# A change to a kernel

A Trainium2 kernel in raw Bass for eight cores. Each change is traced through the code before it is run; then its result is given, and at the end why.

## The inputs

From the reference program:

~~~python
kernel_name = 'mk_seq_preln_d2_jaxref_1024_0c33b2'
~~~

The reference program's inputs, by name, type and shape, before any split over the cores:

~~~text
L0_attn_x: float32 [8, 2048, 1024]
L0_attn_Wqkv: float32 [3072, 1024]
L0_attn_bqkv: float32 [3072]
L0_attn_Wo: float32 [1024, 1024]
L0_attn_bo: float32 [1024]
L0_ffn_W1: float32 [4096, 1024]
L0_ffn_b1: float32 [4096]
L0_ffn_W2: float32 [1024, 4096]
L0_ffn_b2: float32 [1024]
L1_attn_Wq: float32 [1024, 256]
L1_attn_Wk: float32 [1024, 256]
L1_attn_Wv: float32 [1024, 1024]
L1_attn_Wo: float32 [1024, 1024]
L1_ffn_w_gate: int32 [3072, 1024]
L1_ffn_w_up: int32 [3072, 1024]
L1_ffn_w_down: int32 [1024, 3072]
~~~

## The kernel

This version passes the check below. Parts that the changes do not touch are left out, as marked.

~~~python
import itertools
import math
from contextlib import ExitStack
import numpy as np
import concourse.bass as bass
import concourse.mybir as mybir
from concourse.bass_utils import run_bass_kernel_spmd
F32 = mybir.dt.float32
BF16 = mybir.dt.bfloat16
I32 = mybir.dt.int32
AF = mybir.ActivationFunctionType
AL = mybir.AluOpType
AX = mybir.AxisListType
D = 1024
NFC = 8
# ... lines 16 to 30 left out
def host_prepare(inputs):
# ... lines 32 to 43 left out
    H["wo0"] = _tile_km(np.asarray(inputs["L0_attn_Wo"], f32).T)
# ... lines 45 to 50 left out
    for p in range(8):
        for aa in range(2):
            at = (p // 4) * 128 + 32 * ((p % 4) // 2 + 2 * aa) + 16 * (p % 2)
            cols[at:at + 16] = (2 * p + aa) * 16 + np.arange(16)
# ... lines 55 to 67 left out
def build_program(T=2048):
    NT = T // 512
    NTT = T // 128
# ... lines 71 to 74 left out
    NKT = T // 128
# ... lines 76 to 79 left out
    NB = 8 * NT
    nc = bass.Bass("TRN2", target_bir_lowering=False)
    st = ExitStack()
    dram = {"x": nc.dram_tensor("x", [128, NFC * T], F32, kind="ExternalInput").ap()}
    for nm, shp, dt in [
        ("wq0", [8, 128, 1024], F32), ("wk0", [8, 128, 1024], F32), ("wv0", [128, 8 * 1024], F32),
        ("bq0", [128, 8], F32), ("bk0", [128, 8], F32), ("bv0", [128, 8], F32),
        ("wo0", [128, 8 * 1024], F32), ("bo0", [128, 8], F32),
# ... lines 88 to 93 left out
    ]:
        dram[nm] = nc.dram_tensor(nm, shp, dt, kind="ExternalInput").ap()
    dram["out"] = nc.dram_tensor("out", [128, NFC * T], F32, kind="ExternalOutput").ap()
    dram["w1b"] = nc.dram_tensor("w1b", [NFC, 128, FF], BF16, kind="Internal").ap()
    dram["w2b"] = nc.dram_tensor("w2b", [NK0, 128, D], BF16, kind="Internal").ap()
    dram["den"] = nc.dram_tensor("den", [NB, 1024], F32, kind="Internal").ap()
    dram["rden"] = nc.dram_tensor("rden", [NB, 1024], F32, kind="Internal").ap()
    def sem(name):
        return st.enter_context(nc.semaphore(name))
# ... lines 103 to 130 left out
    X = sbuf("X", [128, NFC * T], F32)
    xo = nc.sbuf_base - 4 * NFC * T
    def at(name, cols, dt, off):
        return nc.alloc_sbuf_tensor_at(name, [128, cols], dt, offset=xo + off)
# ... lines 135 to 142 stand in the diff
    TU = [at(f"TU{i}", 1024, F32, R_TU + 4096 * i) for i in range(3)]
    RB = [at(f"RB{i}", 512, F32, R_RB + 2048 * i) for i in range(2)]
    WSL = [at(f"WSL{i}", 1024, F32, R_WSL + 4096 * i) for i in range(3)]
# ... lines 146 to 149 left out
    WQP = [at(f"WQP{i}", 1024, BF16, R_WP + 2048 * i) for i in range(2)]
    WKP = [at(f"WKP{i}", 1024, BF16, R_WP + 4096 + 2048 * i) for i in range(2)]
    WV = [at(f"WV{i}", 8 * 512, BF16, R_WV + 8192 * i) for i in range(2)]
    WO0 = at("WO0", 8 * 1024, BF16, R_WV)
    XB = [at(f"XB{i}", NFC * 512, BF16, R_Y + i * 8192) for i in range(NT)]
# ... lines 155 to 160 left out
    XL = [at(f"XL{i}", NFC * 512, BF16, R_XL + 8192 * i) for i in range(NT)]
# ... lines 162 to 172 left out
    VW = NTT * 1040
    V1 = at("V1", VW, BF16, R_Y)
    K1 = at("K1", 2 * T, BF16, R_TU)
    Q1 = [at(f"Q1{i}", 4 * 512, BF16, R_TU + 8192 + 4096 * i) for i in range(NT)]
    Y1 = [at(f"Y1{i}", 8 * 512, BF16, (R_XL, R_XL + 8192, R_WP, R_WP + 8192)[i]) for i in range(NT)]
# ... lines 178 to 187 left out
    HH = [at(f"HH{i}", 1024, BF16, 2048 * i + (R_Y if i < 16 else R_TU - 32768 if i < 20
                                              else R_WV + 8192 - 40960)) for i in range(NK1)]
    WGS = [at(f"WGS{i}", NFC * 512, BF16, (R_TU + 12288, R_TU + 20480)[i]) for i in range(2)]
# ... lines 191 to 197 stand in the diff
        return XLN0[:, c * T + t0: c * T + t0 + n]
    d_b = sem("d_b")
    d_bv = sem("d_bv")
    d_x = [sem(f"d_x{i}") for i in range(NT)]
    d_wqk = [sem("d_wqk0"), sem("d_wqk1")]
    d_wv = [sem("d_wv0"), sem("d_wv1")]
# ... lines 204 to 221 left out
    def ev_q(e, dst, px, pr):
        return e.tensor_scalar(dst, px, 0.125, BQ8[:, pr:pr + 1], AL.mult, AL.add)
    def ev_k(e, dst, px, pr):
        return e.tensor_scalar_add(dst, px, BK[:, pr:pr + 1])
    def ev_v(tt, hf):
        return v5[:, tt, 4 * hf:4 * hf + 4, 0:3:2, :]
    def bound(e):
        e.drain()
        e.reduce_max(NRED[:, 8:9], NRED[:, 0:4], axis=AX.X)
        e.reduce_max(NRED[:, 9:10], NRED[:, 4:8], axis=AX.X)
# ... lines 232 to 235 left out
    def load_pair(e, pr):
        e.dma_start(WKP[pr % 2][:, :], dram["wk0"][pr]).then_inc(d_wqk[pr % 2], 16)
        e.dma_start(WQP[pr % 2][:, :], dram["wq0"][pr]).then_inc(d_wqk[pr % 2], 16)
    def load_v(e, hf):
        e.dma_start(WV[hf].rearrange("p (c f) -> p c f", f=512),
                    dram["wv0"].rearrange("p (c f) -> p c f", f=1024)[:, :, hf * 512:(hf + 1) * 512]
                    ).then_inc(d_wv[hf], 16)
    with ExitStack() as ps:
# ... lines 244 to 247 left out
        def start_pool(e):
            xv = dram["x"].rearrange("p (c t) -> p c t", c=NFC)
            def load_x(tc):
                e.dma_start(XB[tc].rearrange("p (c t) -> p c t", c=NFC),
# ... lines 252 to 259 stand in the diff
            load_x(3)
            e.wait_ge(d_x[2], 16)
            load_pair(e, 1)
            e.wait_ge(d_x[3], 16)
# ... lines 264 to 278 left out
        def start_pe(e):
            def stats(tc):
                e.wait_ge(d_x[tc], 16)
# ... lines 282 to 292 left out
            def keys(tc):
                e.wait_ge(l_app, tc + 1)
                if tc == 0:
                    e.wait_ge(d_wqk[0], 32)
                for w, WB in enumerate((WKP[0], WQP[0])):
                    if tc > 0:
                        e.wait_ge(ak_ev, 2 * tc - 1 + w)
                    for c in range(NFC):
                        i = e.matmul(PKQ[:, w * 512:(w + 1) * 512], WB[:, c * 128:(c + 1) * 128],
                                     x0s(c, tc * 512, 512), start=(c == 0), stop=(c == NFC - 1))
                    i.then_inc(ak_mm, 1)
            def values(t0, t1):
                for tt in range(t0, t1):
                    if tt == 0:
                        e.wait_ge(d_wv[0], 16)
                    if tt >= 2:
                        e.wait_ge(av_ev, tt - 1)
                    for c in range(NFC):
                        i = e.matmul(PV0[:, (tt % 2) * 512:(tt % 2) * 512 + 512],
                                     x0s(c, tt * 128, 128), WV[0][:, c * 512:(c + 1) * 512],
                                     start=(c == 0), stop=(c == NFC - 1))
                    i.then_inc(av_mm, 1)
            def squares(tc):
# ... lines 316 to 319 left out
                for w, (SRC, PN) in enumerate(((KS, PM), (QS, PE2))):
# ... lines 321 to 327 left out
            values(0, 4)
# ... lines 329 to 331 left out
            values(4, 6)
            keys(2)
            squares(0)
            values(6, 7)
            keys(3)
            squares(1)
            values(7, 8)
            squares(2)
            values(8, 9)
            squares(3)
            values(9, 13)
            e.wait_ge(g_mx, 1)
            e.matmul(PKQ[:, 0:2], ONES_F[:, :], MX2[:, :], start=True, stop=True).then_inc(ag_mm, 1)
            values(13, 16)
        def start_act(e):
            def values(t0, t1):
                for tt in range(t0, t1):
                    e.wait_ge(av_mm, tt + 1)
                    e.activation(ev_v(tt, 0),
                                 PV0[:, (tt % 2) * 512:(tt % 2) * 512 + 512].rearrange(
                                     "p (r g d) -> p r g d", r=4, g=2),
                                 AF.Copy).then_inc(av_ev, 1)
# ... lines 354 to 370 left out
            values(0, 4)
# ... lines 372 to 374 left out
            values(4, 5)
            factors(3)
            values(5, 13)
            e.wait_ge(g_mx, 2)
            e.activation(NRED[:, 10:11], NRED[:, 10:11], AF.Ln)
            values(13, 16)
            e.drain()
        def start_dve(e):
# ... lines 383 to 392 left out
            e.memset(v5[:, :, :, 1, :], 1.0)
            def square(tc):
                e.wait_ge(d_x[tc], 16)
# ... lines 396 to 398 left out
            def evict(tc, w):
                c0 = tc * 512
                e.wait_ge(ak_mm, 2 * tc + 1 + w)
                if w == 0:
                    ev_k(e, KP[0][:, c0:c0 + 512], PKQ[:, 0:512], 0).then_inc(ak_ev, 1)
                else:
                    ev_q(e, QP[0][:, c0:c0 + 512], PKQ[:, 512:1024], 0).then_inc(ak_ev, 1)
            def squares(tc):
                e.drain()
                for dst, src in ((KS, KP[0]), (QS, QP[0])):
                    e.tensor_mul(dst[:, tc * 512:(tc + 1) * 512], src[:, tc * 512:(tc + 1) * 512],
                                 src[:, tc * 512:(tc + 1) * 512]).then_inc(n_sq0, 1)
            def maxima(tc):
                for w, PN in enumerate((PM, PE2)):
                    e.wait_ge(an_mm, 2 * tc + 1 + w)
                    e.reduce_max(NRED[:, 4 * w + tc:4 * w + tc + 1], PN[tc % 2][:, :],
                                 axis=AX.X).then_inc(an_ev, 1)
# ... lines 416 to 462 left out
            e.reduce_max(NRED[:, 10:11], PKQ[:, 0:2], axis=AX.X)
# ... lines 464 to 471 left out
    d_st = [sem(f"d_st{i}") for i in range(3)]
    d_dn = sem("d_dn")
    d_dt = [sem("d_dt0"), sem("d_dt1")]
# ... lines 475 to 484 stand in the diff
    s_rc = sem("s_rc")
    s_nrm = sem("s_nrm")
    t_sum = sem("t_sum")
# ... lines 488 to 534 left out
    up_mm = sem("up_mm")
    g_sil = sem("g_sil")
    g_h = sem("g_h")
# ... lines 538 to 585 stand in the diff
        w1q = dram["w1"].rearrange("c p (q f) -> c q p f", f=1024)
        w1bq = dram["w1b"].rearrange("c p (q f) -> c q p f", f=1024)
        def slab(w, s):
# ... lines 589 to 591 left out
        def norm_bufs(k):
            late = 1 if k in (8, 9) else 0
            own = 1 if k >= 8 else 0
            pool = G[late]
# ... lines 596 to 598 left out
        def cast(e, k, h):
            xv = X.rearrange("p (c t) -> p c t", c=NFC)[:, 4 * h:4 * h + 4, (k % 4) * 512:(k % 4) * 512 + 512]
# ... lines 601 to 605 left out
        def norm_pe(e, k):
            xl, sq, u, m, r, pm, pe2 = norm_bufs(k)
            e.wait_ge(y_cast, 2 * (k + 1))
            if k == 0:
                e.wait_ge(po_ev, NB)
            else:
                e.wait_ge(y_w, k)
            for c in range(NFC):
                e.matmul(pm, ONES_M[:, :], xl[:, c * 512:(c + 1) * 512],
                         start=(c == 0), stop=(c == NFC - 1))
                yield
            e.wait_ge(y_sq, 2 * (k + 1))
            for c in range(NFC):
                i = e.matmul(pe2, ONES_M[:, :], sq[:, c * 512:(c + 1) * 512],
                             start=(c == 0), stop=(c == NFC - 1))
                if c < NFC - 1:
                    yield
            i.then_inc(y_st, 1)
            yield
        def norm_act(e, k):
            xl, sq, u, m, r, pm, pe2 = norm_bufs(k)
            if k not in (8, 9):
                x_done(e, k)
                cast(e, k, 0)
                yield
                cast(e, k, 1)
                yield
# ... lines 633 to 637 left out
            yield
# ... lines 639 to 642 left out
            yield
        def norm_dve(e, k):
            xl, sq, u, m, r, pm, pe2 = norm_bufs(k)
            x3 = xl.rearrange("p (c t) -> p c t", c=NFC)
            if k in (8, 9):
                x_done(e, k)
                cast(e, k, 0)
                yield
                cast(e, k, 1)
                yield
            for h in range(2):
# ... lines 654 to 658 left out
                yield
            e.wait_ge(y_u, k + 1)
            e.tensor_sub(u[:, :], pe2, u[:, :]).then_inc(y_w, 1)
            yield
            for h in range(2):
                e.tensor_sub(x3[:, 4 * h:4 * h + 4, :], x3[:, 4 * h:4 * h + 4, :],
                             m[:, :].unsqueeze(1).broadcast_to([128, 4, 512]))
                yield
            e.drain()
            e.wait_ge(y_r, k + 1)
            for h in range(2):
                e.tensor_mul(x3[:, 4 * h:4 * h + 4, :], x3[:, 4 * h:4 * h + 4, :],
                             r[:, :].unsqueeze(1).broadcast_to([128, 4, 512])).then_inc(y_app, 1)
                yield
        def attn_pe(e):
            def scores(i):
                b, kt = divmod(i, NKT)
                pr, qc = divmod(b, NT)
# ... lines 677 to 741 stand in the diff
                    elif kind == "T":
                        e.wait_ge(t_tot, a + 1)
# ... lines 744 to 750 stand in the diff
                                m = e.matmul(px[:, fc:fc + 1],
# ... lines 752 to 775 stand in the diff
            e.activation(NRED[:, 11:12], NRED[:, 10:11], AF.Exp, scale=0.5)
            e.drain()
            e.activation(NEGC[0][:, :], NRED[:, 11:12], AF.Copy, scale=-1.0)
            e.drain()
            for i in range(NSTEP):
                b, kt = divmod(i, NKT)
                pr, qc = divmod(b, NT)
                e.wait_ge(s_s, i + 1)
                if i >= 4:
# ... lines 785 to 791 stand in the diff
                    e.activation(NRED[:, 11:12], NRED[:, 10:11], AF.Exp, scale=0.5)
                    e.drain()
                    e.activation(NEGC[(pr + 1) % 2][:, :], NRED[:, 11:12], AF.Copy, scale=-1.0)
                    e.drain()
        def attn_dve(e):
            def ternary():
                for w in range(2):
                    for s in range(32):
                        n = w * 64 + s
                        e.wait_ge(d_sl[n % 3], 16 * (n // 3 + 1))
                        e.reduce_sum(RACC[:, s:s + 1], WSL[n % 3][:, :], axis=AX.X,
                                     apply_absolute_value=True).then_inc(t_sum, 1)
                        if s == 31:
                            e.drain()
                            e.reduce_sum(RS1[:, 0:1], RACC[:, 0:32], axis=AX.X)
                            e.drain().then_inc(t_tot, 1)
                        yield
                    for s in range(32):
# ... lines 810 to 815 left out
                        yield
# ... lines 817 to 820 left out
                        yield
            tern = ternary()
            def take_out(b):
                e.wait_ge(s_pv, (b + 1) * NKT)
                e.tensor_copy(TU[b % 3][:, :], G[b % 2][:, :]).then_inc(po_ev, 1)
# ... lines 826 to 828 left out
            def normalize(b):
                pr, qc = divmod(b, NT)
                y0 = pr * T + qc * 512
                e.wait_ge(d_rb[b % 2], 32 * (b // 2 + 1))
                e.tensor_mul(Y[0:64, y0:y0 + 512], TU[b % 3][0:64, 0:512], RB[b % 2][0:64, :])
                e.tensor_mul(Y[64:128, y0:y0 + 512], TU[b % 3][64:128, 512:1024],
                             RB[b % 2][64:128, :]).then_inc(s_nrm, 1)
                e.drain()
            def take_fill(b, j):
                kind, a = FILL[b][j]
                nx = b // NT + 1
                pool = G[(b + 1) % 2]
                px = pool[:, (j % 2) * 512:(j % 2) * 512 + 512]
                e.wait_ge(af_mm, FBASE[b] + j + 1)
                if kind == "K":
                    ev_k(e, KP[nx % 2][:, a * 512:(a + 1) * 512], px, nx).then_inc(f_ev, 1)
                    if a == NT - 1:
                        e.drain()
                        e.tensor_mul(KS[:, :], KP[nx % 2][:, :], KP[nx % 2][:, :]).then_inc(n_sq, 1)
                elif kind == "Q":
                    ev_q(e, QP[nx % 2][:, a * 512:(a + 1) * 512], px, nx).then_inc(f_ev, 1)
                    if a == NT - 1:
                        e.drain()
                        e.tensor_mul(QS[:, :], QP[nx % 2][:, :], QP[nx % 2][:, :]).then_inc(n_sq, 1)
                elif kind == "V":
                    e.tensor_copy(ev_v(a, 1), px.rearrange("p (r g d) -> p r g d", r=4, g=2)
                                  ).then_inc(f_ev, 1)
                elif kind == "NK":
                    e.reduce_max(NRED[:, a:a + 1], px, axis=AX.X).then_inc(f_ev, 1)
                elif kind == "NQ":
                    e.reduce_max(NRED[:, 4 + a:5 + a], px, axis=AX.X).then_inc(f_ev, 1)
                    if a == 3:
                        bound(e)
                elif kind == "GB":
                    e.reduce_max(NRED[:, 10:11], px[:, 0:2], axis=AX.X).then_inc(f_ev, 1)
                    e.drain().then_inc(g_mx, 1)
                elif kind == "T":
                    e.tensor_scalar(THRV[:, 0:1], px[:, 0:1], 1.0 / (32 * 128.0 * 1024.0), 1e-8,
                                    AL.mult, AL.max).then_inc(f_ev, 1)
# ... lines 868 to 872 left out
                else:
                    e.tensor_add(BO2[:, :], px[:, 0:8], BO[:, :]).then_inc(f_ev, 1)
                    e.drain()
            for b in range(NB):
# ... lines 877 to 882 left out
                for j, count in enumerate(pieces_before(b)):
                    for _ in range(count):
                        next(tern, None)
                    if j < len(FILL[b]):
                        take_fill(b, j)
            for _ in tern:
                pass
# ... lines 890 to 897 stand in the diff
            take_out(NB - 1)
            normalize(NB - 3)
            reciprocals(NB - 2)
            for tc in range(NT):
                norm = norm_dve(e, tc - 1) if tc > 0 else iter(())
                for fc in range(NFC):
# ... lines 904 to 912 stand in the diff
                for _ in norm:
                    pass
        def attn_pool(e):
            e.tensor_single_scalar(HMASK[:, :], IOTA16[:, :], 0.0, AL.is_le)
            e.tensor_single_scalar(IOTA16[:, :], IOTA16[:, :], -16.0, AL.is_gt)
            e.drain()
            e.tensor_mul(HMASK[:, :], HMASK[:, :], IOTA16[:, :]).then_inc(c_msk, 1)
# ... lines 920 to 935 stand in the diff
                else:
                    m = w * 32 + r - 32
                    e.wait_ge(t_cmp, m + 1)
# ... lines 939 to 952 stand in the diff
                e.dma_start(dram["rden"][b].rearrange("(p f) -> p f", f=8), DT[b % 2][:, :]
                            ).then_inc(d_rs, 16)
                e.wait_ge(d_rs, 16 * (b + 1))
                if b >= 2:
                    e.wait_ge(s_nrm, b - 1)
# ... lines 958 to 961 left out
            for b in range(NB):
# ... lines 963 to 970 left out
            back(NB - 1)
        def wo0_pe(e):
            for g in range(NFC * NT):
                tc, fc = divmod(g, NFC)
                if tc > 0 and fc == 4:
                    for _ in norm_pe(e, tc - 1):
                        pass
                if fc == 0:
                    e.wait_ge(s_nrm, NB - NT + tc + 1)
                if g >= 4:
                    e.wait_ge(o_ev, g - 3)
                elif g == 0:
                    e.wait_ge(s_exp, NSTEP)
                for c in range(NFC):
                    m = e.matmul(S[:, (g % 4) * 512:(g % 4) * 512 + 512],
                                 WO0[:, c * 1024 + fc * 128: c * 1024 + fc * 128 + 128],
# ... lines 987 to 989 left out
        def wo0_act(e):
            for k in range(NT - 1):
                for _ in norm_act(e, k):
# ... lines 993 to 995 left out
        def ffn0_pe(e):
            for tc in range(NT):
                e.wait_ge(y_app, 2 * (tc + 1))
                for i in range(NK0):
# ... lines 1000 to 1003 left out
                    if i == 10:
                        for _ in norm_pe(e, 3 + tc):
# ... lines 1006 to 1017 left out
                for dcc in range(NFC):
# ... lines 1019 to 1022 left out
                    for k in range(NK0):
                        m = e.matmul(G[1][:, (n % 2) * 512:(n % 2) * 512 + 512],
# ... lines 1025 to 1028 left out
        def ffn0_act(e):
            for tc in range(NT):
                norm = norm_act(e, 3 + tc)
                for i in range(NK0):
# ... lines 1033 to 1036 left out
                    if i in (2, 4, 12, 14):
                        next(norm)
        def ffn0_dve(e):
            for tc in range(NT):
                for _ in norm_dve(e, 3 + tc):
                    pass
                for dcc in range(NFC):
                    n = NFC * tc + dcc
                    e.wait_ge(d_mm, n + 1)
                    e.scalar_tensor_tensor(xs(dcc, tc), G[1][:, (n % 2) * 512:(n % 2) * 512 + 512],
                                           B2[:, dcc:dcc + 1], xs(dcc, tc), AL.add, AL.add
                                           ).then_inc(d_ev, 1)
        def ffn0_sp(e):
# ... lines 1050 to 1058 left out
            e.wait_ge(f_ev, FBASE[NB])
            for n in range(3):
                load_w1(n)
            e.wait_ge(s_nrm, NB)
            load_w2(0)
            load_w2(1)
            e.wait_ge(o_mm, NFC * NT)
            load_w2(2)
            for tc in range(NT):
                for fb in range(8):
                    n = 8 * tc + fb
                    if n + 3 < 8 * NT:
                        e.wait_ge(f_mm, 4 * (n + 1))
                        load_w1(n + 3)
                for dcc in range(8):
                    n = 8 * tc + dcc
                    if n + 3 < 8 * NT:
# ... lines 1076 to 1081 left out
        def qkv1_pe(e):
            e.wait_ge(d_qk1, 32)
            for g, (tc, j) in enumerate(QKV):
                px = S[:, (g % 4) * 512:(g % 4) * 512 + 512]
                if j == 0:
                    e.wait_ge(y_app, 2 * (4 + tc + 1))
                if g == 0:
                    e.wait_ge(f_gel, NK0 * NT)
                elif g >= 4:
# ... lines 1091 to 1093 left out
                for c in range(NFC):
                    if j < 4:
                        W = (WK1, WQ1)[j % 2]
                        m = e.matmul(px, W[:, c * 256 + (j // 2) * 128: c * 256 + (j // 2) * 128 + 128],
                                     XL[tc][:, c * 512:(c + 1) * 512],
                                     start=(c == 0), stop=(c == NFC - 1))
                    else:
                        x0 = c * 512 + ((j - 4) // 2) * 128
                        m = e.matmul(px, XL[tc][:, x0:x0 + 128], WV1[j % 2][:, c * 512:(c + 1) * 512],
                                     start=(c == 0), stop=(c == NFC - 1))
                m.then_inc(j_mm, 1)
                if g == 11:
                    for _ in norm_pe(e, 7):
                        pass
        def v1_tile(tc, j):
            v0 = (4 * tc + (j - 4) // 2) * 1040 + (j % 2) * 520
            return bass.AP(V1[:, 0:64].tensor, v0, [[VW, 128], [130, 4], [66, 2], [1, 64]])
        def v1_psum(px):
            return px.rearrange("p (r g d) -> p r g d", r=4, g=2)
        def qkv1_act(e):
            norm = norm_act(e, 7)
            for g in range(0, len(QKV), 2):
                tc, j = QKV[g]
                px = S[:, (g % 4) * 512:(g % 4) * 512 + 512]
                e.wait_ge(j_mm, g + 1)
                if j < 4:
                    k0 = (j // 2) * T + tc * 512
                    e.activation(K1[:, k0:k0 + 512], px, AF.Copy).then_inc(j_act, 1)
                else:
                    e.activation(v1_tile(tc, j), v1_psum(px), AF.Copy).then_inc(j_act, 1)
                if g in (2, 4, 14, 16):
                    next(norm)
        def qkv1_dve(e):
            e.memset(V1.rearrange("p (n f) -> p n f", f=130)[:, :, 64:66], 1.0)
            e.wait_ge(c_msk, 1)
            e.reduce_sum(QM[:, :], HMASK.rearrange("p (r s) -> p s r", s=2), axis=AX.X)
# ... lines 1130 to 1134 left out
            for g in range(1, len(QKV), 2):
                tc, j = QKV[g]
                px = S[:, (g % 4) * 512:(g % 4) * 512 + 512]
                e.wait_ge(j_mm, g + 1)
                if j < 4:
                    for s in range(2):
                        q0 = (2 * s + j // 2) * 512
                        i = e.tensor_scalar_mul(Q1[tc][:, q0:q0 + 512], px, QM[:, s:s + 1])
                    i.then_inc(j_dve, 1)
                else:
                    e.tensor_copy(v1_tile(tc, j), v1_psum(px)).then_inc(j_dve, 1)
                if g in (5, 7, 15, 17, 19, 21, 23):
                    next(norm)
                elif g in (1, 3, 9, 11, 13, 25, 27, 29):
                    i, h = divmod((1, 3, 9, 11, 13, 25, 27, 29).index(g), 2)
                    e.reduce_sum(xsv[:, 4 * h:4 * h + 4, i, :],
                                 XL[i][:, 2048 * h:2048 * h + 2048].rearrange(
                                     "p (c t k) -> p c t k", c=4, t=4), axis=AX.X)
                elif g == 31:
# ... lines 1154 to 1170 left out
        BLOCK = [(i % 2, i // 2) for i in range(16)] + [(2, p) for p in range(8)] + [(3, p) for p in range(8)]
        STEP = []
        for b in range(NB):
            for kt in range(4 * BLOCK[b][0] + 4):
# ... lines 1175 to 1177 left out
        OGRP = {18: (0, [0, 1]), 19: (0, [2, 3]), 20: (0, [4, 5]), 21: (0, [6, 7]),
                22: (1, [0, 1]), 23: (1, [2, 3]), 24: (1, [4, 5]), 25: (1, [6, 7]),
                27: (2, [0, 1]), 29: (2, [2, 3]), 30: (2, [4, 5]), 31: (2, [6, 7])}
        SUMS = {26: 8, 28: 9}
        NPIECES = {22: (8, 8), 23: (8,), 24: (8,), 26: (9, 9), 27: (8, 8, 9, 9), 28: (8, 8),
                   29: (9, 9), 30: (9, 9)}
        def pieces_by(b, k):
            n = FIRST[b + 1] - FIRST[b]
            total = 8 if b < 16 else 16 if b in SUMS or b in OGRP else 0
# ... lines 1187 to 1190 left out
        def v1_weights(tt, p, aa):
            v0 = tt * 1040 + p * 130 + 2 * aa
            return V1[:, v0:v0 + 128]
        def project(e, px, tc, fc):
            for c in range(NFC):
                m = e.matmul(px, WO1[:, c * 1024 + fc * 128: c * 1024 + fc * 128 + 128],
                             Y1[tc][:, c * 512:(c + 1) * 512],
                             start=(c == 0), stop=(c == NFC - 1))
                if c < NFC - 1:
                    yield
            m.then_inc(u_mm, 1)
            yield
        def att1_pe(e):
            def scores(i):
                b, kt = STEP[i]
                qc, p = BLOCK[b]
# ... lines 1207 to 1217 left out
            def values(i):
                b, kt = STEP[i]
                qc, p = BLOCK[b]
                off = max(0, kt - 4 * qc) * 128
                if kt >= 4 * qc:
                    e.wait_ge(u_msk, 4 * b + kt - 4 * qc + 1)
                else:
                    e.wait_ge(u_sq, i + 1)
                if kt == 0 and b == 1:
                    e.wait_ge(j_prc, 1)
                if kt == 0 and 1 <= b <= 16:
                    e.wait_ge(jf_ev, b)
                if kt == 0 and b >= 2:
                    e.wait_ge(u_po, b - 1)
                    if b - 1 in OGRP:
                        tc, groups = OGRP[b - 1]
                        e.wait_ge(u_add, 8 * tc + groups[-1] + 1)
                    elif b - 1 in SUMS:
                        e.wait_ge(y_w, SUMS[b - 1] + 1)
                for aa in range(2):
                    m = e.matmul(G[b % 2][:, aa * 512 + off:(aa + 1) * 512], v1_weights(kt, p, aa),
                                 P1[i % 4][:, aa * 512 + off:(aa + 1) * 512],
                                 start=(kt == 0), stop=(kt == 4 * qc + 3))
                m.then_inc(u_pv, 1)
            def fill(b):
                pool = G[(b + 1) % 2]
                if b == 0:
                    e.wait_ge(j_xs, 1)
                    e.wait_ge(d_ev, NFC * NT)
# ... lines 1247 to 1281 left out
            for b in range(NB):
                pieces = fill(b)
                done = 0
# ... lines 1285 to 1315 left out
        def take_v1(e, b):
            tc, j = 2 + b // 8, 4 + b % 8
            e.wait_ge(jf_mm, b + 1)
            e.tensor_copy(v1_tile(tc, j), v1_psum(G[(b + 1) % 2][:, 512:1024])).then_inc(jf_ev, 1)
        def take_out1(e, b):
            qc, p = BLOCK[b]
# ... lines 1322 to 1329 left out
        def normalize1(e, b):
            qc, p = BLOCK[b]
# ... lines 1332 to 1337 left out
        def residual1(e, px, tc, fc):
            e.wait_ge(u_mm, 8 * tc + fc + 1)
            e.tensor_add(xs(fc, tc), px, xs(fc, tc)).then_inc(u_add, 1)
        def att1_dve(e):
# ... lines 1342 to 1356 left out
            for b in range(1, NB):
                qc, p = BLOCK[b]
# ... lines 1359 to 1374 left out
                pieces = list(NPIECES.get(b, ()))
# ... lines 1376 to 1419 left out
        def ffn1_pe(e):
            e.wait_ge(u_sq, len(STEP))
            for tch in range(2):
                for i in range(NGU):
# ... lines 1424 to 1436 left out
                    for W, bank, done in ((WGS[n % 2], g % 2, g_mm),
# ... lines 1438 to 1443 left out
                        m.then_inc(done, 1)
                    if g == 4:
                        e.wait_ge(u_po, NB)
                        e.wait_ge(u_nrm, NB)
                        for fc in range(NFC):
                            if fc >= 2:
                                e.wait_ge(u_add, 24 + fc - 1)
# ... lines 1451 to 1456 left out
                for q in range(16):
# ... lines 1458 to 1460 left out
                    if n == 0:
                        e.wait_ge(u_add, NFC * NT)
# ... lines 1463 to 1519 left out
        def later_pool(e):
            e.wait_ge(o_mm, NFC * NT)
# ... lines 1522 to 1527 left out
            for hf in range(2):
                if hf == 1:
                    e.wait_ge(f_mm, NK0 * NT)
# ... lines 1531 to 1552 left out
            e.wait_ge(u_nrm, NB)
# ... lines 1554 to 1607 left out
def kernel(**inputs):
    T = 2048
# ... lines 1610 to 1620 left out
~~~

## The check

Each version is built for the chip and then run in the instruction-level simulator with its race detector on. The run must end, and the outputs must be finite and agree with the reference within bounds. A version can fail by a data race, a semaphore race, a deadlock, NaN or inf, wrong values, a read of memory that it has not written, or a refusal by the build. The simulator fills memory that was never written with NaN and refuses most reads of bytes that still belong to an earlier tile.

## Change 1, to the kernel above

~~~diff
--- before.py
+++ after.py
@@ -135,8 +135,8 @@
     R_Y, R_XL, R_P, R_TU, R_RB = 65536, 98816, 131584, 139776, 152064
     R_WSL, R_TMP, R_WTB, R_QS, R_WP, R_WV = 156160, 168448, 170496, 176640, 184832, 193024
     V0 = at("V0", NTT * 8 * 192, BF16, 0)
-    QP = [at(f"QP{i}", T, BF16, 49152 + 4096 * i) for i in range(2)]
-    KP = [at(f"KP{i}", T, BF16, 57344 + 4096 * i) for i in range(2)]
+    QP = [at(f"QP{i}", T, BF16, 49152 + 8192 * i) for i in range(2)]
+    KP = [at(f"KP{i}", T, BF16, 53248 + 8192 * i) for i in range(2)]
     Y = at("Y0", NFC * T, BF16, R_Y)
     XLN0 = at("XLN0", NFC * T, BF16, R_XL)
     P = [at(f"P{i}", 1024, BF16, R_P + 2048 * i) for i in range(4)]
@@ -191,7 +191,7 @@
     WUS = [at(f"WUS{i}", NFC * 512, BF16, R_WP + 8192 * i) for i in range(2)]
     WU0 = at("WU0", NFC * 512, BF16, R_XL + 3 * 8192)
     WDS = [at(f"WDS{i}", NK1 * 128, BF16, (R_TMP, R_QS)[i]) for i in range(2)]
-    v5 = V0.rearrange("p (t r g d) -> p t r g d", t=NTT, r=8, g=3)
+    v5 = V0.rearrange("p (r t g d) -> p t r g d", t=NTT, r=8, g=3)
     def xs(c, tc):
         return X[:, c * T + tc * 512: c * T + tc * 512 + 512]
     def x0s(c, t0, n):
@@ -252,8 +252,8 @@
                             xv[:, :, tc * 512:(tc + 1) * 512]).then_inc(d_x[tc], 16)
             load_x(0)
             load_pair(e, 0)
+            e.wait_ge(d_x[0], 16)
             load_x(1)
-            e.wait_ge(d_x[0], 16)
             load_v(e, 0)
             load_x(2)
             e.wait_ge(d_x[1], 16)
@@ -475,10 +475,13 @@
     d_rs = sem("d_rs")
     d_rb = [sem("d_rb0"), sem("d_rb1")]
     d_wo0 = sem("d_wo0")
-    d_xr = [sem(f"d_xr{i}") for i in range(NT)]
+    d_xe = sem("d_xe")
+    d_xr = [sem(f"d_xr{i}") for i in range(4)]
     s_s = sem("s_s")
     s_exp = sem("s_exp")
     s_pv = sem("s_pv")
+    p_half = sem("p_half")
+    p_turn = sem("p_turn")
     af_mm = sem("af_mm")
     f_ev = sem("f_ev")
     po_ev = sem("po_ev")
@@ -538,48 +541,53 @@
     n_mm = sem("n_mm")
     n_add = sem("n_add")
     NSTEP = NB * NKT
+    XEARLY = {6: [(c, h) for c in range(4) for h in range(2)],
+              7: [(c, h) for c in (4, 6) for h in range(2)]}
+    XLATE = [(5, 0, 512), (7, 0, 512), (5, 512, T), (7, 512, T)]
     FILL = []
     nv = 0
     for b in range(NB):
         pr, qc = divmod(b, NT)
         row = []
         if pr < 7:
-            row = [[("K", 0), ("K", 1), ("K", 2)], [("K", 3), ("Q", 0), ("Q", 1)],
-                   [("NK", 0), ("Q", 2), ("NK", 1), ("Q", 3), ("NK", 2), ("NK", 3)],
-                   [("NQ", 0), ("NQ", 1), ("NQ", 2), ("NQ", 3), ("GB", 0)]][qc]
+            row = [[("K", 0), ("K", 1), ("K", 2), ("K", 3)], [("Q", 0), ("Q", 1)],
+                   [("NK", 0), ("NK", 1), ("NK", 2), ("NK", 3), ("Q", 2), ("Q", 3)],
+                   [("NQ", 0), ("NQ", 1), ("NQ", 2), ("NQ", 3)]][qc]
+        if pr < 4 and qc % 2 == 1:
+            row += [("V", nv), ("V", nv + 1)]
+            nv += 2
+        if pr < 7 and qc == 3:
+            row.append(("GB", 0))
         if b in (7, 23):
             row = [("T", b // 16)] + row
-        if pr < 4:
-            for place_v in ((), (), (5,), (1, 3, 6))[qc]:
-                row.insert(place_v, ("V", nv))
-                nv += 1
         if b == 28:
             row = [("B", 0)]
         FILL.append(row)
     FBASE = [sum(len(r) for r in FILL[:b]) for b in range(NB + 1)]
-    PIECES = [(5, 5, 5, 5, 5, 5, 2, 7, 7, 7, 7, 7, 7, 7, 7, 8)[b % 16] for b in range(NB)]
+    PIECES = [(5, 5, 5, 4, 5, 5, 3, 7, 9, 8, 6, 6, 8, 8, 6, 6)[b % 16] for b in range(NB)]
     SLABS = []
     for b in range(NB):
         steps = sum(PIECES[b - b % 16:b])
         SLABS.append(64 * (b // 16) + min(steps, 32) + max(0, steps - 32) // 2)
-    SIZE = {"K": 8, "Q": 8, "V": 8, "NK": 1, "NQ": 1, "GB": 4, "T": 1, "B": 64}
+    TURNS = [sum(k in ("K", "Q", "V") for k, _ in r) // 2 for r in FILL]
+    def slots(b):
+        size = {"K": 8, "Q": 8, "V": 8, "NK": 1, "NQ": 1, "T": 1, "B": 64,
+                "GB": 1 if any(k == "V" for k, _ in FILL[b]) else 5}
+        return sum(size[k] for k, _ in FILL[b])
     def pieces_before(b):
-        kinds = [k for k, _ in FILL[b]] or ["B"]
-        has_v = "V" in kinds
+        row = FILL[b]
+        has_v = any(k == "V" for k, _ in row)
         share = []
-        for j, k in enumerate(kinds):
-            if k in ("K", "Q", "V"):
-                share.append(1 if "NQ" in kinds and j > kinds.index("NQ") + 4 else 3)
-            elif k == "NQ" and not has_v:
-                share.append({0: 3, 3: 1}.get(FILL[b][j][1], 0))
-            elif k == "GB" and not has_v:
-                share.append(3)
+        for j, (k, a) in enumerate(row):
+            if k == "V":
+                share.append((3 if row[0][0] == "Q" else 2) if row[j - 1][0] != "V" else 0)
             else:
-                share.append(1 if k == "B" else 0)
+                share.append({("K", 0): 4, ("K", 2): 3, ("Q", 0): 3 if has_v else 5, ("Q", 2): 4,
+                              ("NK", 0): 1, ("NQ", 0): 2 if has_v else 3, ("GB", 0): 1,
+                              ("B", 0): 1}.get((k, a), 0))
+        share.append({"Q": 1 if has_v else 2, "B": 0}.get(row[0][0], 1) if row else 1)
         upto = [PIECES[b] * sum(share[:j + 1]) // sum(share) for j in range(len(share))]
         return [n - m for n, m in zip(upto, [0] + upto)]
-    def fills_of(pair):
-        return FBASE[NT * pair]
     with ExitStack() as ps:
         S = psum("S", [128, 2048], F32, ps)
         G = [psum("G0", [128, 1024], F32, ps), psum("G1", [128, 1024], F32, ps)]
@@ -677,65 +685,96 @@
                 if i >= 2:
                     e.wait_ge(s_exp, i - 1)
                 if qc == 0 and kt == 0 and pr > 0:
-                    e.wait_ge(f_ev, FBASE[b - 2] + 4)
+                    e.wait_ge(f_ev, FBASE[b - 1])
                 for aa in range(2):
                     m = e.matmul(S[:, (i % 2) * 1024 + aa * 512: (i % 2) * 1024 + aa * 512 + 512],
                                  KP[pr % 2][64 * aa:64 * aa + 64, kt * 128:(kt + 1) * 128],
                                  QP[pr % 2][64 * aa:64 * aa + 64, qc * 512:(qc + 1) * 512],
                                  start=True, stop=True)
                 m.then_inc(s_s, 1)
-            def values(i):
+            def values(i, second):
                 b, kt = divmod(i, NKT)
                 pr = b // NT
-                e.wait_ge(s_exp, i + 1)
-                if kt == 0:
+                if second:
+                    e.wait_ge(p_half, i + 1)
+                else:
+                    e.wait_ge(s_exp, i + 1)
+                if kt == 0 and not second:
                     if b >= 2:
                         e.wait_ge(po_ev, b - 1)
                     if b >= 1:
                         e.wait_ge(f_ev, FBASE[b])
                 for aa in range(2):
-                    v0 = kt * 8 * 192 + pr * 192 + 64 * aa
+                    r = 64 * ((aa + kt + second) % 2)
+                    v0 = pr * NTT * 192 + kt * 192 + 64 * aa
+                    m = e.matmul(G[b % 2][:, aa * 512:(aa + 1) * 512], V0[r:r + 64, v0:v0 + 128],
+                                 P[i % 4][r:r + 64, aa * 512:(aa + 1) * 512],
+                                 start=(kt == 0 and not second), stop=(kt == NKT - 1 and second))
+                m.then_inc(s_pv if second else p_half, 1)
+            def last_values(i):
+                b, kt = divmod(i, NKT)
+                e.wait_ge(s_exp, i + 1)
+                for aa in range(2):
+                    v0 = (b // NT) * NTT * 192 + kt * 192 + 64 * aa
                     m = e.matmul(G[b % 2][:, aa * 512:(aa + 1) * 512], V0[:, v0:v0 + 128],
                                  P[i % 4][:, aa * 512:(aa + 1) * 512],
-                                 start=(kt == 0), stop=(kt == NKT - 1))
+                                 start=False, stop=(kt == NKT - 1))
                 m.then_inc(s_pv, 1)
+            def project(px, kind, a, c, r, first, last):
+                if kind == "V":
+                    return e.matmul(px, x0s(c, a * 128, 128)[r:r + 64, :],
+                                    WV[1][r:r + 64, c * 512:(c + 1) * 512], start=first, stop=last)
+                return e.matmul(px, kind[r:r + 64, c * 128:(c + 1) * 128],
+                                x0s(c, a * 512, 512)[r:r + 64, :], start=first, stop=last)
             def fill(b):
                 nx = b // NT + 1
                 pool = G[(b + 1) % 2]
                 if b > 0:
                     e.wait_ge(po_ev, b)
+                turns = sum(TURNS[:b])
+                has_v = any(k == "V" for k, _ in FILL[b])
                 for j, (kind, a) in enumerate(FILL[b]):
                     n = FBASE[b] + j
+                    px = pool[:, (j % 2) * 512:(j % 2) * 512 + 512]
+                    if kind in ("K", "Q", "V"):
+                        if a % 2 == 1:
+                            continue
+                        px2 = pool[:, ((j + 1) % 2) * 512:((j + 1) % 2) * 512 + 512]
+                        if j > 0:
+                            e.wait_ge(f_ev, n)
+                        if kind == "K" and a == 0:
+                            e.wait_ge(d_wqk[nx % 2], 32 * (nx // 2 + 1))
+                        if kind == "V" and a == 0:
+                            e.wait_ge(d_wv[1], 16)
+                        W = {"K": WKP[nx % 2], "Q": WQP[nx % 2], "V": "V"}[kind]
+                        turns += 1
+                        for turn in range(2):
+                            if turn == 1:
+                                e.wait_ge(p_turn, turns)
+                            for c in range(NFC):
+                                first = c == 0 and turn == 0
+                                last = c == NFC - 1 and turn == 1
+                                project(px, W, a, c, 64 * turn, first, last)
+                                m = project(px2, W, a + 1, c, 64 - 64 * turn, first, last)
+                                if c == NFC - 1 and turn == 0:
+                                    m.then_inc(p_turn, 1)
+                                    yield "turn"
+                                elif not last:
+                                    yield ""
+                        m.then_inc(af_mm, 2)
+                        yield "turn"
+                        continue
                     if j > 1:
                         e.wait_ge(f_ev, n - 1)
-                    px = pool[:, (j % 2) * 512:(j % 2) * 512 + 512]
-                    if kind in ("K", "Q"):
-                        WB = WKP[nx % 2] if kind == "K" else WQP[nx % 2]
-                        if kind == "K" and a == 0:
-                            e.wait_ge(d_wqk[nx % 2], 32 * (nx // 2 + 1))
-                        for c in range(NFC):
-                            m = e.matmul(px, WB[:, c * 128:(c + 1) * 128],
-                                         x0s(c, a * 512, 512), start=(c == 0), stop=(c == NFC - 1))
-                            if c < NFC - 1:
-                                yield
-                        m.then_inc(af_mm, 1)
-                    elif kind == "V":
-                        if a == 0:
-                            e.wait_ge(d_wv[1], 16)
-                        for c in range(NFC):
-                            m = e.matmul(px, x0s(c, a * 128, 128), WV[1][:, c * 512:(c + 1) * 512],
-                                         start=(c == 0), stop=(c == NFC - 1))
-                            if c < NFC - 1:
-                                yield
-                        m.then_inc(af_mm, 1)
-                    elif kind in ("NK", "NQ"):
+                    if kind in ("NK", "NQ"):
                         SRC = KS if kind == "NK" else QS
                         e.wait_ge(n_sq, 2 * nx - (1 if kind == "NK" else 0))
                         e.matmul(px, BLK[:, :], SRC[:, a * 512:(a + 1) * 512],
                                  start=True, stop=True).then_inc(af_mm, 1)
                     elif kind == "GB":
-                        for _ in range(SIZE["GB"] - 1):
-                            yield
+                        if not has_v:
+                            for _ in range(4):
+                                yield ""
                         e.wait_ge(g_mx, 2 * nx + 1)
                         e.matmul(px[:, 0:2], ONES_F[:, :], MX2[:, :],
                                  start=True, stop=True).then_inc(af_mm, 1)
@@ -744,7 +783,7 @@
                         e.matmul(px[:, 0:1], ONES_F[:, :], RS1[:, :],
                                  start=True, stop=True).then_inc(af_mm, 1)
                     else:
-                        e.wait_ge(d_wo0, 16)
+                        e.wait_ge(d_wo0, 16 * NFC)
                         e.wait_ge(d_bv, 16)
                         for fc in range(NFC):
                             for c in range(NFC):
@@ -752,24 +791,28 @@
                                              WO0[:, c * 1024 + fc * 128: c * 1024 + fc * 128 + 128],
                                              BV[:, c:c + 1], start=(c == 0), stop=(c == NFC - 1))
                                 if fc + c < 2 * NFC - 2:
-                                    yield
+                                    yield ""
                         m.then_inc(af_mm, 1)
-                    yield
+                    yield ""
             scores(0)
             scores(1)
             for b in range(NB):
                 pieces = fill(b) if FILL[b] else iter(())
-                total = sum(SIZE[k] for k, _ in FILL[b])
+                total = slots(b)
                 done = 0
                 for kt in range(NKT):
                     i = b * NKT + kt
                     if i + 2 < NSTEP:
+                        values(i, False)
                         scores(i + 2)
-                    values(i)
-                    want = min(total, max(0, total * (kt - 2) // 12))
+                        values(i, True)
+                    else:
+                        last_values(i)
+                    want = min(total, max(0, total * (kt - 1) // 11))
                     while done < want:
-                        next(pieces)
                         done += 1
+                        if next(pieces) == "turn":
+                            break
                 for _ in pieces:
                     pass
         def attn_act(e):
@@ -785,7 +828,7 @@
                     e.wait_ge(s_pv, i - 3)
                 e.activation(P[i % 4][:, :], S[:, (i % 2) * 1024:(i % 2) * 1024 + 1024], AF.Exp,
                              bias=NEGC[pr % 2][:, 0:1]).then_inc(s_exp, 1)
-                if qc == NT - 1 and kt == NKT - 1 and pr < 7:
+                if qc == NT - 1 and kt == NKT - 2 and pr < 7:
                     e.wait_ge(g_mx, 2 * (pr + 2))
                     e.activation(NRED[:, 10:11], NRED[:, 10:11], AF.Ln)
                     e.drain()
@@ -890,8 +933,10 @@
             def residual(tc, fc):
                 g = 8 * tc + fc
                 e.wait_ge(o_mm, g + 1)
-                if fc == 0:
-                    e.wait_ge(d_xr[tc], 16)
+                if g == 0:
+                    e.wait_ge(d_xe, 16 * 12)
+                elif fc in (5, 7) and tc < 2:
+                    e.wait_ge(d_xr[2 * tc + fc // 7], 16)
                 e.scalar_tensor_tensor(xs(fc, tc), S[:, (g % 4) * 512:(g % 4) * 512 + 512],
                                        BO2[:, fc:fc + 1], xs(fc, tc), AL.add, AL.add
                                        ).then_inc(o_ev, 1)
@@ -904,9 +949,9 @@
                     residual(tc, fc)
                     if (tc, fc) == (0, 3):
                         reciprocals(NB - 1)
-                    elif (tc, fc) == (0, 5):
+                    elif (tc, fc) == (0, 6):
                         normalize(NB - 2)
-                    elif (tc, fc) == (1, 2):
+                    elif (tc, fc) == (1, 4):
                         normalize(NB - 1)
                     if fc in (0, 1, 4, 5, 6, 7):
                         next(norm, None)
@@ -920,16 +965,30 @@
             def load_slab(n):
                 w, r = divmod(n, 64)
                 e.dma_start(WSL[n % 3][:, :], slab(w, r % 32)).then_inc(d_sl[n % 3], 16)
+            def load_xr(c, t0, t1, done):
+                e.dma_start(X[:, c * T + t0:c * T + t1], dram["x"][:, c * T + t0:c * T + t1]
+                            ).then_inc(done, 16)
             for n in range(3):
                 load_slab(n)
             for n in range(128):
                 for pr in range(6):
                     if n == SLABS[NT * pr]:
                         if pr > 0:
-                            e.wait_ge(af_mm, fills_of(pr))
+                            e.wait_ge(af_mm, FBASE[NT * pr - 1])
                         load_pair(e, pr + 2)
-                        if pr == 4:
-                            e.dma_start(WO0[:, :], dram["wo0"]).then_inc(d_wo0, 16)
+                if 0 <= n - SLABS[17] < NFC:
+                    c = n - SLABS[17]
+                    if c == 0:
+                        e.wait_ge(af_mm, FBASE[16])
+                    e.dma_start(WO0[:, c * 1024:(c + 1) * 1024], dram["wo0"][:, c * 1024:(c + 1) * 1024]
+                                ).then_inc(d_wo0, 16)
+                for pr in range(6, 8):
+                    j = n - SLABS[NT * pr + 1]
+                    if 0 <= j < len(XEARLY[pr]):
+                        if j == 0:
+                            e.wait_ge(s_pv, NT * NKT * pr)
+                        c, h = XEARLY[pr][j]
+                        load_xr(c, h * 1024, h * 1024 + 1024, d_xe)
                 w, r = divmod(n, 64)
                 if r < 32:
                     e.wait_ge(t_sum, w * 32 + r + 1)
@@ -939,14 +998,9 @@
                     e.dma_start(slab_b(w, m % 32), WTB[m % 3][:, :]).then_inc(d_st[m % 3], 16)
                 if n + 3 < 128:
                     load_slab(n + 3)
-            for tc in range(NT):
-                if tc == 0:
-                    e.wait_ge(s_pv, NSTEP)
-                elif tc == 2:
-                    e.wait_ge(s_nrm, NB)
-                e.dma_start(X.rearrange("p (c t) -> p c t", c=NFC)[:, :, tc * 512:(tc + 1) * 512],
-                            dram["x"].rearrange("p (c t) -> p c t", c=NFC)[
-                                :, :, tc * 512:(tc + 1) * 512]).then_inc(d_xr[tc], 16)
+            e.wait_ge(s_pv, NSTEP)
+            for j, (c, t0, t1) in enumerate(XLATE):
+                load_xr(c, t0, t1, d_xr[j])
         def attn_sp(e):
             def back(b):
                 e.wait_ge(s_rc, b + 1)
~~~

### Trace

1. Hunks in order.
 - QP/KP offsets: QP0 49152, KP0 53248, QP1 57344, KP1 61440.
 - `v5`: V0 becomes pair-major.
 - `start_pool`: the `d_x[0]` wait moves ahead of `load_x(1)`.
 - Semaphores `d_xe`, `p_half`, `p_turn` are new.
 - FILL, PIECES, shares and slots are rewritten, and XEARLY/XLATE are added.
 - `attn_pe`: `values` splits into two 64-row halves, K/Q/V fills run in pairs with turns, and `last_values` is new.
 - `attn_act`: the bound update moves from kt 15 to kt 14.
 - `residual`: new waits; two `normalize` calls move.
 - `attn_pool`: WO0 loads in 8 parts, x loads early, and `load_pair` waits on `FBASE[NT * pr - 1]`.

2. Layout. V0 has 16*8*192 bf16 = 49152 bytes, and the four Q/K buffers end at 65536 = R_Y. Each pair of V0 takes 16*192*2 = 6144 bytes. `v0 = pr * NTT * 192 + kt * 192 + 64 * aa` matches `(r t g d)`. The `ev_v` pattern has three free dims (r, g, d), and so has the memset (t, r, d). Unprinted start scratch cannot be placed.

3. Could an early x load overwrite live V0? X chunk c covers bytes 8192c to 8192c+8192.
 - XEARLY[6], chunks 0-3, ends at 32768. It waits `s_pv` 384, so pairs 0-5 (to 36864) are finished.
 - XEARLY[7], chunk 4, ends at 40960, inside pair 6 (to 43008). `s_pv` 448 frees it.
 - Chunk 6 is 49152-57344, exactly QP0 and KP0. Pair 7 uses index 1, and pair 6's scores precede those values on PE.
 - Chunks 5 and 7 cover pair 7's V, QP1 and KP1, and follow `e.wait_ge(s_pv, NSTEP)`.
 DVE writes reach Pool's order through `f_ev`, PE, then `s_pv`.

4. Are all early loads issued? PIECES sums to 32 over the first seven and 64 over the other nine. SLABS[17] = 69, SLABS[25] = 64+40 = 104, SLABS[29] = 64+54 = 118. The x loads fall at n = 104-111 and 118-121, below 128. That is 12 DMAs, matching `16 * 12`. XLATE indices: (tc 0, fc 5) 0, (0,7) 1, (1,5) 2, (1,7) 3, as `2 * tc + fc // 7` gives. Later tc are covered by the 512-to-T parts.

5. Can Pool's new waits starve DVE of slabs? Slab n+3 is loaded in iteration n. At n = 104 Pool needs blocks 0-23 done, while DVE in block 24 uses slabs to 103, already loaded. At n = 118 it needs blocks 0-27, and DVE in block 28 uses up to 117. No cycle.

6. WO0 covers both WV buffers. V fills: two per odd qc, four pairs, 4*4 = 16 tiles, all in rows below 16. `e.wait_ge(af_mm, FBASE[16])` covers their reads. Eight DMAs give 128, and the B fill waits `16 * NFC`, the full total. For `load_pair(pr+2)`, the same buffer is read by K (qc 0) and Q (qc 1, 2) of pair pr-1, all below FBASE[4pr-1].

7. PSUM row tiles in `values`. The Trainium skill's PSUM page says different row tiles may not write one bank × quadrant together. At kt 0, first half: aa 0 rows 0-63 to bank 0, aa 1 rows 64-127 to bank 1. The second half swaps rows after `e.wait_ge(p_half, i + 1)`, whose increment rides on the last first-half matmul. At kt 1, first half: aa 0 rows 64-127, the tile the previous second half used on that bank. Each swap therefore has a wait. The start flag is true only at kt 0 first half, one bank per aa, so no partial sum loses its bits.

8. `last_values` at i = 510 writes with all 128 rows and no `p_half` wait. Step 509 (kt 13) second half used rows 64-127 for aa 1 on that bank. Does this collide? The full operation includes those rows, so it is not a disjoint tile running beside it. The TensorE page says matmuls complete in program order, and the measured collision concerns row tiles of one tiling mode. A detector stricter than that remains a small risk.

9. Paired fills. The pair uses both pool banks with rows 0 and 64, then swaps after `p_turn`. `turns` starts at `sum(TURNS[:b])` and rises once per pair, as does the increment. Before a pair, `f_ev` n means both banks are evicted, and at j = 0 `po_ev` b does it. `m.then_inc(af_mm, 2)` lands after both outputs; DVE's waits for j+1 and j+2 then pass. The quick reference speaks of compute increments of 1; nothing shown says a 2 is refused, though it carries risk. Odd `a` always follows its even partner at j+1.

10. Slot counts. A pair yields 7 + turn + 7 + turn = 16, equal to 2*8. GB yields 1 with V, else 4+1 = 5. B yields 63+1 = 64. `next(pieces)` never runs past the end.

11. ACT now waits for GB before exp 15. Must GB be out by then? For qc 3 with V, total 21: want is 13 at kt 8, but the turn stops at 12; kt 12 stops at 20; kt 13 issues GB. Block 7 (22 slots) stops at 13 and 21, then GB at kt 13. Without V it is out at kt 12. PE reaches kt 13 using exps through 13 only. `g_mx` starts at 2 and gains 2 per pair, giving 2*(pr+2). NEGC alternates, so exp 15 still reads the old one.

12. Score wait `FBASE[b - 1]` covers row b-2, which now ends with Q2, Q3. KS is made in row qc 0 before NK in qc 2. QS follows Q3 and precedes NQ in qc 3. The n_sq values 2nx-1 and 2nx match.

13. DVE shares: a row of length L gives L+1 entries, and `if j < len(FILL[b])` guards the last. An empty row gives [1]; B gives [1, 0]. Every sum is positive and the last `upto` equals PIECES[b].

14. Tail. PE needs s_nrm 29, 30, 31, 32 at tc 0-3. `normalize(29)` precedes the loop, 30 comes at (0,6), 31 at (1,4). At (1,4) PE's `norm_pe(0)` needs y_sq 2, given after fc 1, then issues group 12 for DVE's residual. Does the move expose TU or RB to ACT's norm outputs? The norm buffers are not printed; y_sq 2 already preceded the old position (1,2), so that move removes no wait between them.

15. Removed waits: Pool's `s_nrm` NB guarded only the old x loads, and `later_pool` begins at `o_mm` 32, which follows PE's s_nrm 32. The start-pool move only delays a load.

16. Weighing: no fault found. The riskiest new access is the second-half write into a G bank by the other row tile, closed by `e.wait_ge(p_half, i + 1)`. Residual risks are the full-row `last_values`, the increment of 2 and unprinted aliases. The forecast is a pass.

Verdict before the run: it passes the check (chance of passing: 80 in 100).

### Result

The version passed the check. It also gave the right result on a Trainium2 chip.

## Why change 1 passed

A near version failed with a data race:

~~~text
PsumBankConflict: PSUM bank conflict (core 0): PE WRITE(G0) and the earlier PE WRITE(G0) both use PSUM bank 4, partitions 0-31, and nothing orders them: the earlier instruction is PE instruction #270 and engine PE is only synchronized with PE instructions through #267. PSUM collision: two Tensor Engine matmuls from different row tiles (stationary operands at SBUF partitions 0 and 64, tiling mode 64x128) write the same PSUM bank quadrant (partitions 0-127 and 0-127) without ordering. The PE array runs different row tiles of one tiling mode concurrently; on trn2 this is NRT error 1004 (PSUM_COLLISION) at 4 or more fp32 columns per matmul and silently wrong sums at 1-2 columns.
[cut]
~~~

From that version to this one:

~~~diff
--- before.py
+++ after.py
@@ -481,4 +481,6 @@
     s_exp = sem("s_exp")
     s_pv = sem("s_pv")
+    p_half = sem("p_half")
+    p_turn = sem("p_turn")
     af_mm = sem("af_mm")
     f_ev = sem("f_ev")
@@ -568,4 +570,5 @@
         steps = sum(PIECES[b - b % 16:b])
         SLABS.append(64 * (b // 16) + min(steps, 32) + max(0, steps - 32) // 2)
+    TURNS = [sum(k in ("K", "Q", "V") for k, _ in r) // 2 for r in FILL]
     def slots(b):
         size = {"K": 8, "Q": 8, "V": 8, "NK": 1, "NQ": 1, "T": 1, "B": 64,
@@ -693,5 +696,8 @@
                 b, kt = divmod(i, NKT)
                 pr = b // NT
-                e.wait_ge(s_exp, i + 1)
+                if second:
+                    e.wait_ge(p_half, i + 1)
+                else:
+                    e.wait_ge(s_exp, i + 1)
                 if kt == 0 and not second:
                     if b >= 2:
@@ -705,6 +711,5 @@
                                  P[i % 4][r:r + 64, aa * 512:(aa + 1) * 512],
                                  start=(kt == 0 and not second), stop=(kt == NKT - 1 and second))
-                if second:
-                    m.then_inc(s_pv, 1)
+                m.then_inc(s_pv if second else p_half, 1)
             def last_values(i):
                 b, kt = divmod(i, NKT)
@@ -727,4 +732,5 @@
                 if b > 0:
                     e.wait_ge(po_ev, b)
+                turns = sum(TURNS[:b])
                 has_v = any(k == "V" for k, _ in FILL[b])
                 for j, (kind, a) in enumerate(FILL[b]):
@@ -742,5 +748,8 @@
                             e.wait_ge(d_wv[1], 16)
                         W = {"K": WKP[nx % 2], "Q": WQP[nx % 2], "V": "V"}[kind]
+                        turns += 1
                         for turn in range(2):
+                            if turn == 1:
+                                e.wait_ge(p_turn, turns)
                             for c in range(NFC):
                                 first = c == 0 and turn == 0
@@ -748,6 +757,9 @@
                                 project(px, W, a, c, 64 * turn, first, last)
                                 m = project(px2, W, a + 1, c, 64 - 64 * turn, first, last)
-                                if not last:
-                                    yield "turn" if c == NFC - 1 else ""
+                                if c == NFC - 1 and turn == 0:
+                                    m.then_inc(p_turn, 1)
+                                    yield "turn"
+                                elif not last:
+                                    yield ""
                         m.then_inc(af_mm, 2)
                         yield "turn"
~~~

The riskiest point is the second visit to a G bank from the other 64 rows. At kt 0, aa 0 writes the first bank of `G[b % 2]` from rows 0-63, then from rows 64-127. `e.wait_ge(p_half, i + 1)` holds the second half until `m.then_inc(s_pv if second else p_half, 1)` has fired on the last first-half matmul. One increment covers both matmuls, since the TensorE page says matmuls complete in program order. The next step keeps each bank's row tile, so it needs no further swap wait. Paired fills swap behind `e.wait_ge(p_turn, turns)`.

The near version had neither wait. Its second half waited only on `s_exp`, which the first half had already waited for, and its fill turns had no wait between them. The message reports stationary operands at partitions 0 and 64 writing bank 4. S fills four banks, so bank 4 is G0's first. PE instruction #270 was covered by nothing, synchronization reaching only #267. The pair is likely a first-half and a second-half `values` matmul; the message does not name the helper.

The deciding rule, in both the message and the PSUM page, is that different row tiles of one tiling mode writing one bank quadrant need explicit ordering. The old kernel used all 128 rows for these G writes, so no such swap existed there.

The trace in hindsight. The forecast was right. Step 7 decided it, and step 9 did the same for the fill turns. Recounted: the PIECES parts are 32 and 64; SLABS 69, 104 and 118; 12 early x loads; 16 yields per pair; GB out at kt 13 with V and kt 12 without.

The passing run settles for the checker, and the correct chip run for that run, the doubts about `last_values` without a `p_half` wait and about `m.then_inc(af_mm, 2)`. Step 8's argument that a full-row matmul does not run beside a row tile was partly a guess. Steps 2 and 14 left start scratch and norm buffers open, because their lines are not printed.

To carry over. When a full-row matmul accumulation is split into 64-row halves that swap PSUM banks, check at every swap that a PE wait which covers the last matmul of the other row tile, or an explicit drain, stands before it; a wait on input readiness does not by itself order the two writes.
